# A change to a kernel

A Trainium2 kernel in raw Bass. Each change is traced through the code before it is run; then its result is given, and at the end why.

## The inputs

From the reference program:

~~~python
kernel_name = 'mk_vit_tower_d1_tok_img1024_r4_ebd50e'
~~~

The reference program's inputs, by name, type and shape:

~~~text
x: float32 [64, 3, 256, 256]
L0_tok_scharr: float32 [2, 1, 3, 3]
L0_attn_w: float32 [256]
L0_attn_u: float32 [256]
L0_attn_time_mix_k: float32 [1, 1, 256]
L0_attn_time_mix_v: float32 [1, 1, 256]
L0_attn_time_mix_r: float32 [1, 1, 256]
L0_attn_Wk: float32 [256, 256]
L0_attn_Wv: float32 [256, 256]
L0_attn_Wr: float32 [256, 256]
L0_attn_Wo: float32 [256, 256]
L0_ffn_Wg: float32 [8, 256]
L0_ffn_ln_scale: float32 [8, 256]
L0_ffn_ln_bias: float32 [8, 256]
L0_ffn_W1: float32 [8, 256, 64]
L0_ffn_b1: float32 [8, 64]
L0_ffn_W2: float32 [8, 64, 256]
L0_ffn_b2: float32 [8, 256]
~~~

## The kernel

This version passes the check below. Parts that the changes do not touch are left out, as marked.

~~~python
import concourse.bass as bass
from concourse import mybir
from contextlib import ExitStack
F32 = mybir.dt.float32
F32R = mybir.dt.float32r
BF16 = mybir.dt.bfloat16
ALU = mybir.AluOpType
ACT = mybir.ActivationFunctionType
AXIS_X = mybir.AxisListType.X
GRAY_WEIGHTS = (0.2989, 0.587, 0.114)
LN_EPS = 1e-5
NEVER = -1e38
BONUS_CAP = 40.0
MASK_OUT = -float(2 ** 40)
LOAD, GRAY, EDGE, WKV, PROJ, FFN = range(6)
# ... lines 16 to 26 stand in the diff
    def is_step(self, n):
        return isinstance(self.j, int) and UNROLL * self.j + self.u == n
    def first(self):
# ... lines 30 to 36 left out
    def count(self, stage, per_pair, k, back=0):
        v = self.j * (UNROLL * per_pair) + (per_pair * (self.u - stage - back) + k)
        return min(max(0, v), per_pair * self.pairs) if isinstance(v, int) else v
# ... lines 40 to 42 left out
def vision_layer(nc, x, scharr, w, u, time_mix_k, time_mix_v, time_mix_r, Wk, Wv, Wr, Wo,
                 Wg, ln_scale, ln_bias, W1, b1, W2, b2, out):
    B, NCOL, T, D = x.shape
    E, _, H = W1.shape
    P = 128
    PAIRS = B // 2
    HALF = T // P
    CH = D // P
    NB = HALF * 2
    NM = E * H // P
# ... lines 53 to 55 left out
    ROW_SCALE, ROW_BIAS, ROW_B1 = 10, 10 + E * CH, 10 + 2 * E * CH
    ROWS = ROW_B1 + NM
    ROW_TILE = 32
    TILES = T // ROW_TILE
    PITCH = D + 2
    IMAGE = (T + 2) * PITCH
    TAPS = 3 * ROW_TILE + 6
    X_DMAS = 10
    gray_dram = nc.dram_tensor("gray_dram", [2, 2, T + 2, PITCH], F32).ap()
    with ExitStack() as ctx:
# ... lines 66 to 87 left out
        abs_a = sb("abs_a", [P, HALF, 2 * D])
# ... lines 89 to 95 left out
        route = sb("route", [P, NB, P], BF16)
# ... lines 97 to 111 left out
        params = sb("params", [P, ROWS])
# ... lines 113 to 115 left out
        wg_t = sb("wg_t", [P, CH, ROW_TILE])
        logits_t = sb("logits_t", [P, P])
        w1_hi, w1_lo = [sb(f"w1_{n}", [P, CH, E * H], F32R) for n in ("hi", "lo")]
        b1_full = sb("b1_full", [P, NM])
        w2_sb = sb("w2_sb", [P, NM, D])
        b2_parts = sb("b2_parts", [P, D], BF16)
# ... lines 122 to 126 left out
        eps = sb("eps", [P, 2])
        descending = sb("descending", [P, E])
        scharr_dj = sb("scharr_dj", [P, 6])
        w_raw = [t[:, h:h + 2, :] for t, h in ((gate, 0), (gate, 2), (bonus, 0), (normed2, 0))]
        wg_raw = edge[3][0:E, 0, :]
        params_raw = edge[3][0:ROWS, 1, 0:P]
        b2_raw = edge[3][:, 2, :]
        b2_rest = edge[3][:, 3, :]
        b2_mid = den_state[:, 0, 0:128].bitcast(BF16)
        w1_scaled = resid[0][:, :, :].rearrange("p (a b) d -> p a (b d)", a=CH)
        late_flat = resid[3][:, :, :].rearrange("p b d -> p (b d)")
        color_w = late_flat[:, 0:6 * ROW_TILE].rearrange("p (c j r) -> p c j r", c=2, j=3)
# ... lines 139 to 150 stand in the diff
        route_ps = bank[BANK_ROUTE][:, 0:256].bitcast(BF16)
        params_ps = bank[BANK_PARAMS][:, 0:ROWS]
        wg_ps, b1_ps = bank[BANK_EXPERTS][:, 0:CH * E], bank[BANK_EXPERTS][:, 64:64 + NM * E]
        planes_in = [sem(f"planes_in{i}") for i in range(2)]
        s_outside, s_shade, s_zeros, s_scharr_all_in = [sem(n) for n in ("outside", "shade", "zeros", "scharr_all_in")]
        s_color_part = sem("color_part")
        s_params_in, s_scharr_dj_in, s_borders = sem("params_in"), sem("scharr_dj_in"), sem("borders")
        s_wo_in = sem("wo_in")
        s_w_in, s_wg_in, s_w1_in, s_w2_in = sem("w_in"), sem("wg_in"), sem("w1_in"), sem("w2_in")
        s_b2_in = sem("b2_in")
        s_cleared, s_built = sem("cleared"), sem("built")
        s_dve_setup, s_act_setup, s_pe_setup = sem("dve_setup"), sem("act_setup"), sem("pe_setup")
# ... lines 163 to 166 left out
        s_scaled = sem("scaled")
        s_edge_ps, s_abs, s_edge = sem("edge_ps"), sem("abs"), sem("edge_done")
        s_stats, s_moments, s_log_var, s_rstd = [[sem(f"{n}{i}") for i in range(2)] for n in (
            "stats", "moments", "log_var", "rstd")]
        s_shift, s_normed, s_normed_ps, s_normed_t = sem("shift"), sem("normed"), sem("normed_ps"), sem("normed_t")
        s_diff, s_mix_k, s_mix_v, s_mix_r = sem("diff"), sem("mix_k"), sem("mix_v"), sem("mix_r")
        s_k_ps, s_v_ps, s_r_ps, s_v, s_gate = sem("k_ps"), sem("v_ps"), sem("r_ps"), sem("v"), sem("gate")
# ... lines 174 to 184 left out
        s_high_k = sem("high_k")
        s_low_k = sem("low_k")
# ... lines 187 to 191 left out
        def wait(eng, semaphore, value):
            if not isinstance(value, int) or value > 0:
                eng.wait_ge(semaphore, value)
        def load_colors(eng, pair, i):
            buf, base = pair % 2, (2 * pair + i) * NCOL * T * D
            for color in range(NCOL):
                src = bass.AP(x.tensor, base + color * T * D, [[D, ROW_TILE], [ROW_TILE * D, TILES], [1, D]])
# ... lines 199 to 202 left out
            for k in range(2):
                src = bass.AP(x.tensor, base + (ROW_TILE - 1 + k) * D,
# ... lines 205 to 208 left out
        def load_rows(eng, buf, i):
            base = (2 * buf + i) * IMAGE
            for dj in range(3):
                src = bass.AP(gray_dram.tensor, base + PITCH + dj,
# ... lines 213 to 215 left out
            for k in range(2):
                src = bass.AP(gray_dram.tensor, base + k * (ROW_TILE + 1) * PITCH,
                              [[1, 3], [ROW_TILE * PITCH, TILES], [1, D]])
                first = 3 * ROW_TILE + 3 * k
# ... lines 220 to 225 stand in the diff
            for i in range(UNROLL):
                if i in setup_before:
                    setup_before[i]()
# ... lines 229 to 240 left out
        def _(sp):
            def load_plane(plane, j, c, buf):
                first = j * (UNROLL * 2) + 2 * c
                for half in range(HALF):
                    src = x[bass.ds(first, 2), plane, half * P:(half + 1) * P, :]
                    sp.dma_start(planes[buf][:, 2 * half:2 * half + 2, plane, :], src.rearrange("n p w -> p n w")
                                 ).then_inc(planes_in[buf], 16)
            def load_blue(j, c, buf):
                for half in range(HALF):
                    first = j * (UNROLL * 2) + 2 * c
# ... lines 251 to 270 stand in the diff
                    wait(sp, s_green, at.count(LOAD, 16 * HALF, 16 * HALF, back=2 + FIRST))
                    load_plane(0, at.j, at.u, b)
                    wait(sp, s_edge_ps, at.count(LOAD, 4, 4, back=3))
                    load_plane(1, at.j, at.u, b)
                    wait(sp, rows_loaded[b], at.dma_count(LOAD, X_DMAS, back=2))
                    load_blue(at.j, at.u, b)
                if at.has_later(GRAY):
                    b = at.buf(GRAY)
                    wait(sp, s_green, at.count(GRAY, 16 * HALF, 16 * HALF, back=FIRST))
                    if not at.has(LOAD):
                        wait(sp, s_edge_ps, at.count(GRAY, 4, 4, back=2))
                    if at.is_step(FIRST + GRAY):
                        sp.wait_ge(s_borders, 32)
                    for i in range(2):
                        load_rows(sp, b, i)
                if at.has(FFN):
                    b = at.buf(FFN, 4)
                    for half in range(HALF):
                        wait(sp, s_result, at.count(FFN, 2, half + 1))
                        first = at.j * (UNROLL * 2) + 2 * (at.u - FFN)
                        dst = out[bass.ds(first, 2), half * P:(half + 1) * P, :].rearrange("n p w -> p n w")
                        sp.dma_start(dst, resid[b][:, 2 * half:2 * half + 2, :]).then_inc(stored[b], 16)
            run_steps(sp, step, {3: load_later_weights})
            for i in range(4):
# ... lines 295 to 315 stand in the diff
            pool.memset(normed_t[:, :, 0:1], 0.0)
            pool.memset(max_state[:, :, 0:1], NEVER)
            for t in (fresh, decay):
                pool.memset(t[:, :, 0:1], 0.0)
            for e in range(E):
# ... lines 321 to 343 stand in the diff
                b = at.buf(GRAY)
                wait(pool, s_turn, at.count(GRAY, 2, 0, back=FIRST))
                wait(pool, blue_in[b], at.dma_count(GRAY, HALF, back=FIRST))
                wait(pool, s_scaled, at.count(GRAY, 2, 2, back=FIRST))
                pool.tensor_tensor(pool_turn[:, :], pool_turn[:, :], pool_turn[:, :], ALU.add).then_inc(s_turn, 1)
# ... lines 349 to 353 left out
                pool.tensor_tensor(pool_turn[:, :], pool_turn[:, :], pool_turn[:, :], ALU.add).then_inc(s_turn, 1)
# ... lines 355 to 359 left out
        def _(dve):
            own = [0]
            def done(ins):
                own[0] += 1
                ins.then_inc(s_dve_setup, 1)
                dve.wait_ge(s_dve_setup, own[0])
# ... lines 366 to 384 stand in the diff
                if di > 0:
                    ins.then_inc(s_color_part, 1)
                    dve.wait_ge(s_color_part, di)
                    done(dve.tensor_tensor(color_w[0:TAPS, :, :, :], color_w[0:TAPS, :, :, :],
# ... lines 389 to 397 stand in the diff
                        if di == 0:
                            ins = dve.tensor_scalar(conv_w[0:TAPS, c, :], taps[0:TAPS, di, :], weight, None, ALU.mult)
                        else:
                            ins = dve.scalar_tensor_tensor(out=conv_w[0:TAPS, c, :], in0=taps[0:TAPS, di, :],
# ... lines 402 to 404 left out
                dve.wait_ge(s_cleared, CLEARED_IDENT)
                done(dve.tensor_copy(ident_bf[:, :], ident[:, :]))
                assert own[0] == SETUP_CONV
            def setup_projections(at):
                if not at.is_step(EDGE):
                    return
                dve.wait_ge(s_built, 1)
# ... lines 412 to 416 left out
                dve.wait_ge(s_pe_setup, PE_PROJECTIONS)
# ... lines 418 to 422 left out
            def scale_weights(i, scale):
                done(dve.tensor_scalar(w_t[i][:, :, :].rearrange("p a d -> p (a d)"), bank[BANK_W[i]][:, :],
                                       scale, None, ALU.mult))
                if i in SPLIT:
# ... lines 427 to 433 stand in the diff
                    done(dve.tensor_tensor(w1_scaled[:, ct, :].rearrange("p (e h) -> p e h", e=E),
                                           w1_raw[:, ct, :].rearrange("p (e h) -> p e h", e=E),
                                           cols.unsqueeze(2).to_broadcast([P, E, H]), ALU.mult))
# ... lines 437 to 454 stand in the diff
                done(dve.tensor_tensor(b2_rest, b2_raw, b2_mid, ALU.subtract))
                done(dve.tensor_copy(b2_high[0:E, :], b2_mid[0:E, :]))
                done(dve.tensor_copy(b2_mid, b2_rest))
# ... lines 458 to 463 stand in the diff
                    return
                if half == 0:
                    wait(dve, s_abs, at.count(EDGE, 4, 2))
                elif half == 1:
                    wait(dve, s_abs, at.count(EDGE, 4, 4))
                hh = edge[at.buf(EDGE, 4)][:, 2 * half:2 * half + 2, :].rearrange("p i w -> p (i w)")
                dve.tensor_tensor(hh, hh, abs_a[:, half, :], ALU.add).then_inc(s_edge, 1)
            def edge_stats(at):
                if not at.has(EDGE):
                    return
                wait(dve, s_edge, at.count(EDGE, 2, 2))
# ... lines 475 to 484 left out
            def aggregate(i, stage, at):
                if not at.has(stage):
                    return
                for b in range(NB):
                    ins = dve.bn_aggr(moments[i][:, b, :], stats[i][:, b, :])
                ins.then_inc(s_moments[i], 1)
            def edge_shift(at):
                if not at.has(EDGE):
                    return
                wait(dve, s_rstd[0], at.count(EDGE, 1, 1))
                dve.scalar_tensor_tensor(out=neg_shift[:, :], in0=moments[0][:, :, 0], scalar=-1.0,
                                         in1=rstd[0][:, :], op0=ALU.mult, op1=ALU.mult).then_inc(s_shift, 1)
            def step_difference(at):
                if not at.has(EDGE):
                    return
                wait(dve, s_normed_t, at.count(EDGE, 2, 2))
                dve.tensor_tensor(step_diff[:, :, :], normed_t[:, :, 1:T + 1], normed_t[:, :, 0:T],
                                  ALU.subtract).then_inc(s_diff, 1)
            def mix(i, stage, mix_done, at):
# ... lines 504 to 507 left out
                for ct in range(CH):
                    seg = slice(2 * ct, 2 * ct + 2)
                    ins = dve.scalar_tensor_tensor(
# ... lines 511 to 530 left out
            def gap_of(ct, at):
                if not at.has(WKV):
                    return
                wait(dve, s_max, at.count(WKV, 2, ct + 1))
                dve.tensor_tensor(gap[:, 2 * ct:2 * ct + 2, :], pair_view(bank[BANK_K[ct]]),
                                  max_state[:, 2 * ct:2 * ct + 2, 0:T], ALU.subtract).then_inc(s_gap, 1)
            def den_scan(at):
                if not at.has(WKV):
                    return
                wait(dve, s_fresh, at.count(WKV, 1, 1))
                dve.tensor_tensor_scan(flat(den_state), flat(decay), flat(fresh), 0.0,
                                       ALU.mult, ALU.add).then_inc(s_den_state, 1)
            def fresh_values(at):
                if not at.has(WKV):
                    return
                dve.tensor_tensor(fresh[:, :, 1:T + 1], fresh[:, :, 1:T + 1], v_sb[:, :, :],
                                  ALU.mult).then_inc(s_fresh_v, 1)
            def denominator(at):
                if not at.has(WKV):
                    return
                wait(dve, s_bonus, at.count(WKV, 1, 1))
                wait(dve, s_den_state, at.count(WKV, 1, 1))
                dve.tensor_tensor(den[:, :, :], bonus[:, :, :], den_state[:, :, 0:T], ALU.add).then_inc(s_den, 1)
            def num_scan(at):
                if not at.has(WKV):
                    return
                wait(dve, s_fresh_v, at.count(WKV, 1, 1))
                dve.tensor_tensor_scan(flat(num_state), flat(decay), flat(fresh), 0.0,
                                       ALU.mult, ALU.add).then_inc(s_num_state, 1)
            def bonus_values(at):
                if not at.has(WKV):
                    return
                wait(dve, s_v, at.count(WKV, 2, 2))
                wait(dve, s_den, at.count(WKV, 1, 1))
                dve.tensor_tensor(bonus[:, :, :], bonus[:, :, :], v_sb[:, :, :], ALU.mult)
            def numerator(at):
                if not at.has(WKV):
                    return
                wait(dve, s_num_state, at.count(WKV, 1, 1))
                dve.tensor_tensor(bonus[:, :, :], bonus[:, :, :], num_state[:, :, 0:T], ALU.add)
            def gate_numerator(at):
                if not at.has(WKV):
                    return
                dve.scalar_tensor_tensor(out=bonus[:, :, :], in0=gate[:, :, :], scalar=1.0, in1=bonus[:, :, :],
                                         op0=ALU.add, op1=ALU.mult).then_inc(s_gated, 1)
            def gated_wkv(at):
                if not at.has(PROJ):
                    return
                wait(dve, s_recip, at.count(PROJ, 1, 1))
                wait(dve, s_gated, at.count(PROJ, 1, 1))
                dve.tensor_tensor(rwkv[:, :, :], bonus[:, :, :], den[:, :, :], ALU.mult).then_inc(s_rwkv, 1)
            def residual(half, at):
                if not at.has(PROJ):
                    return
                wait(dve, s_wo_ps, at.count(PROJ, 2, half + 1))
                b = at.buf(PROJ, 4)
                if half == 0:
                    wait(dve, stored[b], at.dma_count(PROJ, HALF, n=4, back=4))
# ... lines 589 to 635 left out
            def result(half, at):
                if not at.has(FFN):
                    return
# ... lines 639 to 647 stand in the diff
                rank_hits(at)
                edge_sum(0, at)
                mix(2, WKV, s_mix_r, at)
# ... lines 651 to 656 left out
                if at.has(PROJ):
                    wait(dve, s_stats[1], at.count(PROJ, 1, 1))
                edge_stats(at)
                aggregate(1, PROJ, at)
                if at.has(EDGE):
                    wait(dve, s_stats[0], at.count(EDGE, 1, 1))
                    dve.memset(tick[:, :], 0.0)
                aggregate(0, EDGE, at)
                den_scan(at)
                normalise2(at)
# ... lines 667 to 673 stand in the diff
                numerator(at)
                result(0, at)
# ... lines 676 to 681 left out
                gate_numerator(at)
                best_hits(at)
# ... lines 684 to 696 stand in the diff
            rows += [(ROW_SCALE, ln_scale.rearrange("e (r c) -> (e r) c", c=P)),
                     (ROW_BIAS, ln_bias.rearrange("e (r c) -> (e r) c", c=P)),
# ... lines 699 to 719 stand in the diff
                act.wait_ge(s_dve_setup, SETUP_PARAMS)
                act.activation(exp_w[:, :], params[:, ROW_W:ROW_W + CH], ACT.Exp).then_inc(s_act_setup, 1)
            def log_denominator(at):
                if not at.has(PROJ):
                    return
                wait(act, s_den, at.count(PROJ, 1, 1))
                act.activation(den[:, :, :], den[:, :, :], ACT.Ln).then_inc(s_log_den, 1)
            def reciprocal(at):
                if not at.has(PROJ):
                    return
                wait(act, s_log_den, at.count(PROJ, 1, 1))
                act.activation(den[:, :, :], den[:, :, :], ACT.Exp, scale=-1.0).then_inc(s_recip, 1)
            def absolute(n, at):
                if not at.has(EDGE):
# ... lines 734 to 741 stand in the diff
                b = at.buf(GRAY)
                if c == 0:
                    wait(act, planes_in[b], at.dma_count(GRAY, 2 * HALF, back=FIRST))
                act.activation(planes[b][:, :, c, :], planes[b][:, :, c, :], ACT.Copy,
                               scale=GRAY_WEIGHTS[c] / GRAY_WEIGHTS[2]).then_inc(s_scaled, 1)
            def copy_v(ct, at):
                if not at.has(WKV):
                    return
                if ct == 0:
                    wait(act, s_v_ps, at.count(WKV, 2, 1))
                act.activation(v_sb[:, 2 * ct:2 * ct + 2, :], pair_view(bank[BANK_V[ct]]), ACT.Copy).then_inc(s_v, 1)
            def fresh_arg(at):
                if not at.has(WKV):
                    return
                for ct in range(CH):
# ... lines 757 to 760 left out
            def decay_arg(at):
# ... lines 762 to 767 left out
            def decay_of(at):
                if not at.has(WKV):
                    return
                wait(act, s_decay_arg, at.count(WKV, 1, 1))
                act.activation(decay[:, :, 1:T + 1], decay[:, :, 1:T + 1], ACT.Exp, scale=-1.0)
            def fresh_of(at):
                if not at.has(WKV):
                    return
                wait(act, s_fresh_arg, at.count(WKV, 1, 1))
                act.activation(fresh[:, :, 1:T + 1], fresh[:, :, 1:T + 1], ACT.Exp, scale=-1.0).then_inc(s_fresh, 1)
            def bonus_arg(at):
# ... lines 779 to 786 left out
            def bonus_of(at):
                if not at.has(WKV):
                    return
                act.activation(bonus[:, :, :], bonus[:, :, :], ACT.Exp, bias=cap[:, :], scale=-1.0).then_inc(s_bonus, 1)
# ... lines 791 to 815 left out
            def gate_of(ct, at):
                if not at.has(WKV):
                    return
                wait(act, s_r_ps, at.count(WKV, 2, ct + 1))
                act.activation(gate[:, 2 * ct:2 * ct + 2, :], pair_view(bank[BANK_R[ct]]), ACT.Tanh, scale=0.5
                               ).then_inc(s_gate, 1)
# ... lines 822 to 839 left out
            def copy_normed(ct, at):
                if not at.has(EDGE):
                    return
                wait(act, s_normed_ps, at.count(EDGE, 2, ct + 1))
                act.activation(normed_t[:, 2 * ct:2 * ct + 2, 1:T + 1], pair_view(bank[BANK_NORMED[ct]]),
                               ACT.Copy).then_inc(s_normed_t, 1)
            def high_part(i, stage, high_done, at):
                if not at.has(stage):
                    return
                if i == 0:
                    wait(act, s_mix_k, at.count(stage, 1, 1))
                act.activation(part_hi[i][:, :, :], mixed[i][:, :, :], ACT.Copy).then_inc(high_done, 1)
            def copy_logits(at):
                if not at.has(FFN):
# ... lines 854 to 868 stand in the diff
                absolute(3, at)
                bonus_arg(at)
# ... lines 871 to 882 left out
                copy_v(1, at)
                copy_normed2_high(0, at)
# ... lines 885 to 891 stand in the diff
                copy_normed(1, at)
                copy_normed2_high(1, at)
# ... lines 894 to 896 left out
            act.wait_ge(s_built, 1)
            run_steps(act, step, {3: lambda: act.wait_ge(s_dve_setup, SETUP_PROJECTIONS),
                                  5: lambda: act.wait_ge(s_dve_setup, SETUP_ALL)})
        @block.tensor
        def _(pe):
# ... lines 902 to 910 left out
            pe.wait_ge(s_dve_setup, SETUP_FIRST)
            def setup_projections(at):
                if not at.is_step(EDGE):
                    return
                pe.wait_ge(s_cleared, CLEARED_IDENT)
                pe.wait_ge(s_params_in, 16 * 8)
                pe.transpose(params_ps, params_raw, ident[0:ROWS, 0:ROWS]).then_inc(s_pe_setup, 1)
                pe.wait_ge(s_w_in, 48)
                for i in range(3):
                    ins = transposed_weights(i)
                ins.then_inc(s_pe_setup, 1)
            def before_projections():
# ... lines 923 to 929 stand in the diff
                pe.wait_ge(s_wo_in, 16)
                transposed_weights(3)
# ... lines 932 to 934 left out
                pe.wait_ge(s_w1_in, 32)
                for m in range(NM):
                    for ct in range(CH):
# ... lines 938 to 953 stand in the diff
                half, c = divmod(n, 2)
# ... lines 955 to 965 stand in the diff
                            ins = pe.matmul(sums[ROW_TILE * q:ROW_TILE * (q + 1), :, to:to + width],
                                            color_w[0:TAPS, c, dj, :], rows[:, q, :, of:of + width],
# ... lines 968 to 979 left out
            def project_k(ct, at):
# ... lines 981 to 988 left out
            def project_v(ct, at):
                if not at.has(WKV):
                    return
                if ct == 1:
                    wait(pe, s_abs, at.count(WKV, 4, 4, back=-1))
                project(1, ct, bank[BANK_V[ct]], s_v_ps)
# ... lines 995 to 1081 left out
            def transpose_logits(at):
# ... lines 1083 to 1085 left out
                pe.transpose(bank[BANK_LOGITS][:, 0:P], logits_t[:, :], ident[:, :]).then_inc(s_logits, 1)
            def second_layer(half, at):
# ... lines 1088 to 1091 left out
                elif half == 1:
                    wait(pe, s_gate, at.count(FFN, 2, 2, back=-2))
                for i in range(2):
                    ps = bank[BANK_Y[half]][:, i * D:(i + 1) * D]
                    rows = slice(half * P, (half + 1) * P)
                    for m in range(NM):
# ... lines 1098 to 1104 stand in the diff
                transpose_logits(at)
                convolve(2, at)
                project_k(0, at)
# ... lines 1108 to 1117 left out
                project_v(1, at)
                mask_out(at)
                project_r(0, at)
# ... lines 1121 to 1134 stand in the diff
_OUTS = [((64, 256, 256), 'float32')]
def kernel(**inputs):
    import numpy as _np
# ... lines 1138 to 1153 left out
~~~

## The check

Each version is built for the chip and then run in the instruction-level simulator with its race detector on. The run must end, and the outputs must be finite and agree with the reference within bounds. A version can fail by a data race, a semaphore race, a deadlock, NaN or inf, wrong values, a read of memory that it has not written, or a refusal by the build. The simulator fills memory that was never written with NaN and refuses most reads of bytes that still belong to an earlier tile.

## Change 1, to the kernel above

~~~diff
--- before.py
+++ after.py
@@ -16,11 +16,12 @@
 UNROLL = 4
 FIRST = 2
 SPLIT = (0,)
-WARM_UP = 6
-SETUP_FIRST, SETUP_PARAMS, SETUP_PROJECTIONS, SETUP_CONV, SETUP_W1, SETUP_ALL = 3, 4, 10, 15, 19, 29
+WARM_UP = 8
+SETUP_FIRST, SETUP_CONV, SETUP_B2, SETUP_PARAMS, SETUP_PROJECTIONS, SETUP_W1, SETUP_OUTPUT, SETUP_ALL = (
+    3, 8, 15, 16, 22, 26, 27, 29)
 PE_PARAMS, PE_PROJECTIONS, PE_EXPERTS = 1, 2, 3
 MASKED = 3
-CLEARED_TAPS, CLEARED_IDENT, CLEARED_B2, CLEARED_ALL = 4, 6, 7, 18
+CLEARED_B2, CLEARED_TAPS, CLEARED_IDENT, CLEARED_ALL = 1, 5, 7, 17
 class Step:
     def __init__(self, j, u, pairs):
         self.j, self.u, self.pairs = j, u, pairs
@@ -139,12 +140,14 @@
         color_part = late_flat[:, 6 * ROW_TILE:12 * ROW_TILE].rearrange("p (c j r) -> p c j r", c=2, j=3)
         scharr_all = late_flat[:, 12 * ROW_TILE:12 * ROW_TILE + 18]
         shade = late_flat[:, 12 * ROW_TILE + 18:12 * ROW_TILE + 19]
+        scharr_shaded = late_flat[:, 12 * ROW_TILE + 19:12 * ROW_TILE + 37]
         zeros = resid[2][:, :, :].rearrange("p b d -> p (b d)")[:, 0:2 * (T + 1)]
         zero_pairs = zeros[0:4, :]
         w1_raw = hidden[:, 0:2, :, :].rearrange("p a b c -> p a (b c)")
         bank = [ctx.enter_context(nc.psum_tensor(f"bank{i}", [P, 512], F32)) for i in range(8)]
         BANK_EDGE, BANK_WO, BANK_K, BANK_V, BANK_R = (1, 7, 2, 4), (6, 2), (1, 5), (3, 4), (3, 2)
         BANK_HIDDEN, BANK_NORMED2, BANK_Y, BANK_NORMED = (0, 6, 7, 1), (3, 6), (0, 2), (7, 1)
+        BANK_SECOND_EDGE = (2, 4, 7, 0)
         BANK_LOGITS_T, BANK_LOGITS, BANK_ROUTE = 0, 5, 2
         BANK_W, BANK_PARAMS, BANK_EXPERTS = (0, 5, 6, 6), 3, 0
         logits = bank[BANK_LOGITS][:, 0:P].rearrange("p (b e) -> p b e", b=NB)[:, :, 0:E]
@@ -220,6 +223,8 @@
                 eng.dma_start(rows_in[buf][first:first + 3, :, i, :], src).then_inc(rows_loaded[buf], 16)
         def gray_rows(buf, half):
             return gray_dram[buf, :, 1 + half * P:1 + (half + 1) * P, 1:D + 1].rearrange("i p w -> p i w")
+        def edge_bank(n, at):
+            return bank[(BANK_SECOND_EDGE if at.is_step(EDGE + 1) else BANK_EDGE)[n]]
         def pair_view(ps):
             return ps[:, :].rearrange("p (i w) -> p i w", i=2)
         def run_steps(eng, step, setup_before={}):
@@ -251,20 +256,24 @@
                     src = x[bass.ds(first, 2), 2, half * P:(half + 1) * P, :]
                     sp.dma_start(gray_rows(buf, half), src.rearrange("n p w -> p n w")).then_inc(blue_in[buf], 16)
             load_colors(sp, 0, 0)
-            load_colors(sp, 1, 0)
-            for src, dst in zip((Wk, Wv), w_raw):
+            for ct in range(CH):
+                sp.dma_start(w1_raw[:, ct, :].rearrange("p (e h) -> p e h", e=E),
+                             W1[:, ct * P:(ct + 1) * P, :].rearrange("e p h -> p e h")).then_inc(s_w1_in, 16)
+            for src, dst in zip((Wk, Wv, Wr), w_raw):
                 sp.dma_start(dst, src.rearrange("(a p) c -> p a c", p=P)).then_inc(s_w_in, 16)
+            for i in range(2):
+                load_colors(sp, 1, i)
             def load_later_weights():
-                for ct in range(CH):
-                    sp.dma_start(w1_raw[:, ct, :].rearrange("p (e h) -> p e h", e=E),
-                                 W1[:, ct * P:(ct + 1) * P, :].rearrange("e p h -> p e h")).then_inc(s_w1_in, 16)
-                sp.wait_ge(s_cleared, CLEARED_B2)
-                for i in range(3):
-                    sp.dma_start(b2_raw[32 * i:32 * i + E, :], b2).then_inc(s_b2_in, 16)
                 sp.dma_start(w_raw[3], Wo.rearrange("(a p) c -> p a c", p=P)).then_inc(s_wo_in, 16)
                 sp.dma_start(wg_raw, Wg).then_inc(s_wg_in, 16)
                 sp.dma_start(w2_sb[:, :, :], W2.rearrange("e h d -> (e h) d").rearrange("(m p) d -> p m d", p=P)
                              ).then_inc(s_w2_in, 16)
+                sp.wait_ge(s_zeros, 1)
+                sp.dma_start(bass.AP(gray_dram.tensor, 0, [[IMAGE, 4], [(T + 1) * PITCH + 1, 2], [1, T + 1]]),
+                             zero_pairs[:, 0:T + 1].unsqueeze(1).to_broadcast([4, 2, T + 1])).then_inc(s_borders, 16)
+                sp.dma_start(bass.AP(gray_dram.tensor, D + 1, [[IMAGE, 4], [PITCH, T + 1], [1, 2]]),
+                             zero_pairs.rearrange("p (t k) -> p t k", k=2),
+                             allow_slow_non_contiguous=True).then_inc(s_borders, 16)
             def step(at):
                 if at.has_later(LOAD):
                     b = at.buf(LOAD)
@@ -295,21 +304,22 @@
                 sp.wait_ge(stored[i], 16 * HALF * PAIRS // 4)
         @block.gpsimd
         def _(pool):
+            pool.memset(b2_raw, 0.0).then_inc(s_cleared, 1)
             pool.memset(taps[:, :, :], 0.0).then_inc(s_cleared, 1)
-            pool.wait_ge(s_cleared, 1)
+            pool.wait_ge(s_cleared, 2)
             for di in range(3):
                 for dj in range(3):
                     rows = slice(ROW_TILE * dj, ROW_TILE * (dj + 1))
                     pool.affine_select(out=taps[rows, di, :], in_=taps[rows, di, :], compare_op=ALU.not_equal,
                                        fill=1.0, base=1 - di, pattern=[[-1, ROW_TILE]], channel_multiplier=1)
             pool.memset(taps[3 * ROW_TILE:TAPS, 2, ROW_TILE - 1:ROW_TILE], 1.0).then_inc(s_cleared, 1)
-            pool.wait_ge(s_cleared, 2)
+            pool.wait_ge(s_cleared, 3)
             pool.memset(taps[3 * ROW_TILE:3 * ROW_TILE + 3, 2, ROW_TILE - 1:ROW_TILE], 0.0).then_inc(s_cleared, 1)
-            pool.wait_ge(s_cleared, 3)
+            pool.wait_ge(s_cleared, 4)
             pool.memset(taps[3 * ROW_TILE:3 * ROW_TILE + 3, 0, 0:1], 1.0).then_inc(s_cleared, 1)
             pool.wait_ge(s_cleared, CLEARED_TAPS)
             pool.memset(ident[:, :], 0.0).then_inc(s_cleared, 1)
-            pool.wait_ge(s_cleared, 5)
+            pool.wait_ge(s_cleared, 6)
             pool.affine_select(out=ident[:, :], in_=ident[:, :], compare_op=ALU.not_equal, fill=1.0,
                                base=0, pattern=[[-1, P]], channel_multiplier=1).then_inc(s_cleared, 1)
             pool.memset(pool_turn[:, :], 0.0)
@@ -321,23 +331,22 @@
                 pool.memset(descending[:, e:e + 1], float(E - e))
             pool.memset(cap[:, :], BONUS_CAP)
             pool.memset(eps[:, 0:1], LN_EPS)
-            pool.memset(eps[:, 1:2], LN_EPS * LN_EPS).then_inc(s_built, 1)
-            pool.memset(b2_raw, 0.0).then_inc(s_cleared, 1)
+            pool.memset(eps[:, 1:2], LN_EPS * LN_EPS)
+            pool.memset(b2_parts[:, :], 0.0)
+            pool.memset(wg_t[:, :, :], 0.0)
+            pool.memset(route[:, :, :], 0.0).then_inc(s_built, 1)
             pool.memset(mask_rows[:, :], MASK_OUT).then_inc(s_cleared, 1)
-            pool.wait_ge(s_cleared, CLEARED_B2 + 1)
+            pool.wait_ge(s_cleared, CLEARED_IDENT + 1)
             for g in range(NM):
                 rows = slice(32 * g, 32 * (g + 1))
                 pool.affine_select(out=mask_rows[rows, :], in_=mask_rows[rows, :], compare_op=ALU.is_ge, fill=0.0,
                                    base=0, pattern=[[1, E * H]], channel_multiplier=-H).then_inc(s_cleared, 1)
-                pool.wait_ge(s_cleared, CLEARED_B2 + 2 + 2 * g)
+                pool.wait_ge(s_cleared, CLEARED_IDENT + 2 + 2 * g)
                 pool.affine_select(out=mask_rows[rows, :], in_=mask_rows[rows, :], compare_op=ALU.is_ge, fill=0.0,
                                    base=H - 1, pattern=[[-1, E * H]], channel_multiplier=H).then_inc(s_cleared, 1)
-                pool.wait_ge(s_cleared, CLEARED_B2 + 3 + 2 * g)
+                pool.wait_ge(s_cleared, CLEARED_IDENT + 3 + 2 * g)
             pool.tensor_scalar(mask_rows[:, :], mask_rows[:, :], -1.0, MASK_OUT, ALU.mult, ALU.add
                                ).then_inc(s_cleared, 1)
-            pool.memset(b2_parts[:, :], 0.0)
-            pool.memset(wg_t[:, :, :], 0.0)
-            pool.memset(route[:, :, :], 0.0).then_inc(s_cleared, 1)
             def step(at):
                 if not at.has_later(GRAY):
                     return
@@ -366,19 +375,20 @@
             for b in range(2):
                 dve.memset(rows_in[b][3 * ROW_TILE:TAPS, 0, :, :], 0.0).then_inc(s_outside, 1)
                 dve.memset(rows_in[b][3 * ROW_TILE:TAPS, TILES - 1, :, :], 0.0).then_inc(s_outside, 1)
-            dve.memset(zeros, 0.0).then_inc(s_zeros, 1)
+                if b == 0:
+                    dve.memset(zeros, 0.0).then_inc(s_zeros, 1)
             for color in range(NCOL):
                 dve.memset(shade[ROW_TILE * color:ROW_TILE * (color + 1), :], GRAY_WEIGHTS[color])
             for n in range(6):
                 dve.memset(shade[3 * ROW_TILE:TAPS - n, :], GRAY_WEIGHTS[2 - n % 3]).then_inc(s_shade, 1)
                 dve.wait_ge(s_shade, n + 1)
             dve.wait_ge(s_scharr_all_in, 16)
-            done(dve.tensor_scalar(scharr_all[0:TAPS, :], scharr_all[0:TAPS, :], shade[0:TAPS, :], 0.5,
+            done(dve.tensor_scalar(scharr_shaded[0:TAPS, :], scharr_all[0:TAPS, :], shade[0:TAPS, :], 0.5,
                                    ALU.mult, ALU.mult))
             dve.wait_ge(s_cleared, CLEARED_TAPS)
             for di in range(3):
                 for c in range(2):
-                    weights = scharr_all[0:TAPS, 9 * c + 3 * di:9 * c + 3 * di + 3]
+                    weights = scharr_shaded[0:TAPS, 9 * c + 3 * di:9 * c + 3 * di + 3]
                     ins = dve.tensor_tensor((color_w if di == 0 else color_part)[0:TAPS, c, :, :],
                                             taps[0:TAPS, di, :].unsqueeze(1).to_broadcast([TAPS, 3, ROW_TILE]),
                                             weights.unsqueeze(2).to_broadcast([TAPS, 3, ROW_TILE]), ALU.mult)
@@ -389,9 +399,12 @@
                                            color_part[0:TAPS, :, :, :], ALU.add))
             assert own[0] == SETUP_FIRST
             def setup_conv():
-                dve.wait_ge(s_scharr_dj_in, 80)
-                done(dve.tensor_scalar(scharr_dj[0:TAPS, :], scharr_dj[0:TAPS, :], 0.5 * GRAY_WEIGHTS[2], None,
-                                       ALU.mult))
+                for dj in range(3):
+                    rows = slice(ROW_TILE * dj, ROW_TILE * (dj + 1))
+                    dve.tensor_scalar(scharr_dj[rows, :], scharr_all[rows, dj::3], 0.5 * GRAY_WEIGHTS[2], None, ALU.mult)
+                dve.wait_ge(s_scharr_dj_in, 32)
+                done(dve.tensor_scalar(scharr_dj[3 * ROW_TILE:TAPS, :], scharr_dj[3 * ROW_TILE:TAPS, :],
+                                       0.5 * GRAY_WEIGHTS[2], None, ALU.mult))
                 for di in range(3):
                     for c in range(2):
                         weight = scharr_dj[0:TAPS, 3 * c + di:3 * c + di + 1]
@@ -427,7 +440,6 @@
                     done(dve.tensor_copy(w_hi[i][:, :, :], w_t[i][:, :, :]))
                     done(dve.tensor_tensor(w_lo[i][:, :, :], w_t[i][:, :, :], w_hi[i][:, :, :].bitcast(F32), ALU.subtract))
             def setup_first_layer():
-                setup_conv()
                 dve.wait_ge(s_w1_in, 32)
                 for ct in range(CH):
                     cols = params[:, ROW_SCALE + ct:ROW_BIAS:CH]
@@ -437,18 +449,8 @@
                 done(dve.tensor_copy(w1_hi[:, :, :], w1_scaled))
                 done(dve.tensor_tensor(w1_lo[:, :, :], w1_scaled, w1_hi[:, :, :].bitcast(F32), ALU.subtract))
                 assert own[0] == SETUP_W1
-            def setup_rest():
-                dve.wait_ge(s_pe_setup, PE_EXPERTS)
-                dve.wait_ge(s_cleared, CLEARED_ALL)
-                scale_weights(3, 0.5)
-                done(dve.tensor_copy(wg_t[:, :, 0:E], wg_ps.rearrange("p (c e) -> p c e", c=CH)))
-                for m in range(NM):
-                    for i in range(2):
-                        rows = slice(64 * i, 64 * i + 64)
-                        col = m * E + 2 * m + i
-                        ins = dve.tensor_tensor(b1_full[rows, m:m + 1], b1_ps[rows, col:col + 1],
-                                                params[rows, ROW_B1 + m:ROW_B1 + m + 1], ALU.add)
-                done(ins)
+            def setup_b2():
+                dve.wait_ge(s_built, 1)
                 dve.wait_ge(s_b2_in, 48)
                 b2_high = b2_parts[:, :]
                 done(dve.tensor_copy(b2_mid, b2_raw))
@@ -458,6 +460,20 @@
                 done(dve.tensor_copy(b2_high[32:32 + E, :], b2_mid[32:32 + E, :]))
                 done(dve.tensor_tensor(b2_rest, b2_rest, b2_mid, ALU.subtract))
                 done(dve.tensor_copy(b2_high[64:64 + E, :], b2_rest[64:64 + E, :]))
+                assert own[0] == SETUP_B2
+            def setup_output():
+                dve.wait_ge(s_pe_setup, PE_EXPERTS)
+                scale_weights(3, 0.5)
+                assert own[0] == SETUP_OUTPUT
+            def setup_rest():
+                done(dve.tensor_copy(wg_t[:, :, 0:E], wg_ps.rearrange("p (c e) -> p c e", c=CH)))
+                for m in range(NM):
+                    for i in range(2):
+                        rows = slice(64 * i, 64 * i + 64)
+                        col = m * E + 2 * m + i
+                        ins = dve.tensor_tensor(b1_full[rows, m:m + 1], b1_ps[rows, col:col + 1],
+                                                params[rows, ROW_B1 + m:ROW_B1 + m + 1], ALU.add)
+                done(ins)
                 assert own[0] == SETUP_ALL
             def edge_sum(half, at):
                 if not at.has(EDGE):
@@ -639,9 +655,56 @@
                 wait(dve, s_y_ps, at.count(FFN, 2, half + 1))
                 total = resid[at.buf(FFN, 4)][:, 2 * half:2 * half + 2, :]
                 dve.tensor_tensor(total, pair_view(bank[BANK_Y[half]]), total, ALU.add).then_inc(s_result, 1)
+            def first_two_pairs(at, after):
+                edge_sum(0, at)
+                setup_b2()
+                edge_sum(1, at)
+                edge_stats(at)
+                dve.wait_ge(s_stats[0], 1)
+                aggregate(0, EDGE, at)
+                edge_shift(at)
+                setup_projections(at)
+                step_difference(at)
+                mix(0, EDGE, s_mix_k, at)
+                mix(1, EDGE, s_mix_v, at)
+                low_part(0, EDGE, s_low_k, at)
+                mix(2, WKV, s_mix_r, after)
+                edge_sum(0, after)
+                edge_sum(1, after)
+            def first_state(at, after):
+                running_max(0, at)
+                gap_of(0, at)
+                running_max(1, at)
+                gap_of(1, at)
+                edge_stats(at)
+                dve.wait_ge(s_stats[0], 2)
+                aggregate(0, EDGE, at)
+                setup_first_layer()
+                den_scan(at)
+                edge_shift(at)
+                denominator(at)
+                bonus_values(at)
+                fresh_values(at)
+                num_scan(at)
+                setup_output()
+                numerator(at)
+                gate_numerator(at)
+                gated_wkv(after)
+                step_difference(at)
+                mix(0, EDGE, s_mix_k, at)
+                mix(1, EDGE, s_mix_v, at)
+                low_part(0, EDGE, s_low_k, at)
+                setup_rest()
             def step(at):
+                if at.is_step(EDGE):
+                    first_two_pairs(at, Step(0, WKV, PAIRS))
+                    return
+                if at.is_step(WKV):
+                    first_state(at, Step(1, PROJ - UNROLL, PAIRS))
+                    return
                 running_max(0, at)
-                gated_wkv(at)
+                if not at.is_step(PROJ):
+                    gated_wkv(at)
                 gap_of(0, at)
                 running_max(1, at)
                 gap_of(1, at)
@@ -667,7 +730,6 @@
                 denominator(at)
                 bonus_values(at)
                 edge_shift(at)
-                setup_projections(at)
                 fresh_values(at)
                 num_scan(at)
                 normed2_low(0, at)
@@ -684,13 +746,13 @@
                 normed2_low(1, at)
             def flat(t):
                 return t[:, :, :].rearrange("p s t -> p (s t)")
-            run_steps(dve, step, {3: setup_first_layer, 4: setup_rest})
+            setup_conv()
+            run_steps(dve, step)
         @block.scalar
         def _(act):
             act.dma_start(scharr_all[0:TAPS, :], bass.AP(scharr.tensor, 0, [[0, TAPS], [1, 18]])
                           ).then_inc(s_scharr_all_in, 16)
             load_colors(act, 0, 1)
-            load_colors(act, 1, 1)
             rows = [(ROW_W, w.rearrange("(r c) -> r c", c=P)), (ROW_U, u.rearrange("(r c) -> r c", c=P))]
             rows += [(r, t.rearrange("a b (r c) -> (a b r) c", c=P))
                      for r, t in zip(ROW_TM, (time_mix_k, time_mix_v, time_mix_r))]
@@ -699,21 +761,13 @@
                      (ROW_B1, b1.rearrange("e h -> (e h)").rearrange("(r c) -> r c", c=P))]
             for r, src in rows:
                 act.dma_start(params_raw[r:r + src.shape[0], :], src).then_inc(s_params_in, 16)
-            act.dma_start(w_raw[2], Wr.rearrange("(a p) c -> p a c", p=P)).then_inc(s_w_in, 16)
-            for dj in range(3):
-                act.dma_start(scharr_dj[ROW_TILE * dj:ROW_TILE * (dj + 1), :],
-                              bass.AP(scharr.tensor, dj, [[0, ROW_TILE], [3, 6], [1, 1]]),
-                              allow_slow_non_contiguous=True).then_inc(s_scharr_dj_in, 16)
             for k in range(2):
                 act.dma_start(scharr_dj[3 * ROW_TILE + 3 * k:3 * ROW_TILE + 3 * k + 3, :],
                               bass.AP(scharr.tensor, 0, [[1, 3], [3, 6], [1, 1]]),
                               allow_slow_non_contiguous=True).then_inc(s_scharr_dj_in, 16)
-            act.wait_ge(s_zeros, 1)
-            act.dma_start(bass.AP(gray_dram.tensor, 0, [[IMAGE, 4], [(T + 1) * PITCH + 1, 2], [1, T + 1]]),
-                          zero_pairs[:, 0:T + 1].unsqueeze(1).to_broadcast([4, 2, T + 1])).then_inc(s_borders, 16)
-            act.dma_start(bass.AP(gray_dram.tensor, D + 1, [[IMAGE, 4], [PITCH, T + 1], [1, 2]]),
-                          zero_pairs.rearrange("p (t k) -> p t k", k=2),
-                          allow_slow_non_contiguous=True).then_inc(s_borders, 16)
+            act.wait_ge(s_cleared, CLEARED_B2)
+            for i in range(3):
+                act.dma_start(b2_raw[32 * i:32 * i + E, :], b2).then_inc(s_b2_in, 16)
             def decay_rate(at):
                 if not at.is_step(EDGE):
                     return
@@ -734,8 +788,10 @@
                     return
                 wait(act, s_edge_ps, at.count(EDGE, 4, n + 1))
                 half, c = divmod(n, 2)
+                if at.is_step(EDGE + 1) and c == 0:
+                    act.wait_ge(s_edge, half + 1)
                 total = edge[at.buf(EDGE, 4)][:, 2 * half:2 * half + 2, :].rearrange("p i w -> p (i w)")
-                act.activation((abs_a[:, half, :], total)[c], bank[BANK_EDGE[n]][:, :], ACT.Abs).then_inc(s_abs, 1)
+                act.activation((abs_a[:, half, :], total)[c], edge_bank(n, at)[:, :], ACT.Abs).then_inc(s_abs, 1)
             def scaled(c, at):
                 if not at.has_later(GRAY):
                     return
@@ -854,15 +910,56 @@
                     return
                 wait(act, s_logits_ps, at.count(FFN, 1, 1))
                 act.activation(logits_t[:, :], bank[BANK_LOGITS_T][:, 0:P], ACT.Copy).then_inc(s_logits_t, 1)
+            def first_two_pairs(at, after):
+                for n in range(4):
+                    absolute(n, at)
+                reciprocal_std(0, EDGE, at)
+                normalise(at)
+                decay_rate(at)
+                absolute(0, after)
+                absolute(1, after)
+                copy_normed(0, at)
+                copy_normed(1, at)
+            def first_state(at, after):
+                high_part(0, WKV, s_high_k, at)
+                absolute(2, at)
+                absolute(3, at)
+                scaled(0, at)
+                scaled(1, at)
+                copy_v(0, at)
+                bonus_arg(at)
+                decay_arg(at)
+                fresh_arg(at)
+                decay_of(at)
+                fresh_of(at)
+                copy_v(1, at)
+                bonus_of(at)
+                reciprocal_std(0, EDGE, at)
+                normalise(at)
+                log_denominator(after)
+                reciprocal(after)
+                gate_of(0, at)
+                gate_of(1, at)
+                copy_normed(0, at)
+                copy_normed(1, at)
+                act.preload_act_table_set("natural_log_exp_and_others")
             def step(at):
                 if at.u == 0 and at.first():
                     act.preload_act_table_set("natural_log_exp_and_others")
-                log_denominator(at)
+                if at.is_step(EDGE):
+                    first_two_pairs(at, Step(0, WKV, PAIRS))
+                    return
+                if at.is_step(WKV):
+                    first_state(at, Step(1, PROJ - UNROLL, PAIRS))
+                    return
+                if not at.is_step(PROJ):
+                    log_denominator(at)
                 copy_logits(at)
                 high_part(0, WKV, s_high_k, at)
                 absolute(0, at)
                 absolute(1, at)
-                reciprocal(at)
+                if not at.is_step(PROJ):
+                    reciprocal(at)
                 scaled(0, at)
                 scaled(1, at)
                 absolute(2, at)
@@ -885,7 +982,6 @@
                 gelu(2, at)
                 gelu(3, at)
                 normalise(at)
-                decay_rate(at)
                 gate_of(1, at)
                 copy_normed2(0, at)
                 copy_normed(0, at)
@@ -923,7 +1019,7 @@
                 pe.wait_ge(s_dve_setup, SETUP_PROJECTIONS)
             def experts_ready(at):
                 if at.is_step(PROJ):
-                    pe.wait_ge(s_dve_setup, SETUP_ALL)
+                    pe.wait_ge(s_dve_setup, SETUP_OUTPUT)
             def setup_experts(at):
                 if not at.is_step(WKV):
                     return
@@ -938,16 +1034,18 @@
                         ins = pe.matmul(b1_ps[:, m * E:(m + 1) * E], w1_raw[:, ct, m * P:(m + 1) * P],
                                         params[:, ROW_BIAS + ct:ROW_B1:CH], start=(ct == 0), stop=(ct == CH - 1))
                 ins.then_inc(s_pe_setup, 1)
-            def before_gray():
-                pe.wait_ge(s_dve_setup, SETUP_CONV)
             def before_experts():
                 pe.wait_ge(s_w2_in, 16)
                 pe.wait_ge(s_cleared, CLEARED_ALL)
+                pe.wait_ge(s_dve_setup, SETUP_ALL)
             def convolve(n, at):
                 if not at.has(EDGE):
                     return
                 if n == 0:
                     wait(pe, rows_loaded[at.buf(EDGE)], at.dma_count(EDGE, X_DMAS))
+                if at.is_step(EDGE + 1):
+                    pe.wait_ge(*((s_abs, 3), (s_abs, 4), (s_normed_t, 1), (s_dve_setup, SETUP_PARAMS + 1))[n])
+                elif n == 0:
                     wait(pe, s_normed_t, at.count(EDGE, 2, 2, back=1))
                 elif n == 2:
                     wait(pe, s_result, at.count(EDGE, 2, 2, back=4))
@@ -955,11 +1053,11 @@
                 rows = rows_in[at.buf(EDGE)][0:TAPS, 4 * half:4 * half + 4, :, :]
                 if at.has_later(EDGE):
                     for q in range(4):
-                        ins = pe.matmul(bank[BANK_EDGE[n]][ROW_TILE * q:ROW_TILE * (q + 1), :],
+                        ins = pe.matmul(edge_bank(n, at)[ROW_TILE * q:ROW_TILE * (q + 1), :],
                                         conv_w[0:TAPS, c, :], rows[:, q, :, :].rearrange("p i w -> p (i w)"),
                                         start=True, stop=True)
                 else:
-                    sums = pair_view(bank[BANK_EDGE[n]])
+                    sums = pair_view(edge_bank(n, at))
                     for dj, to, of in ((1, 0, 0), (0, 1, 0), (2, 0, 1)):
                         width = D - (dj != 1)
                         for q in range(4):
@@ -1098,7 +1196,33 @@
                         pe.matmul(ps, hidden[:, m, i, rows], w2_sb[:, m, :], start=(m == 0), stop=False)
                     ins = pe.matmul(ps, route_t[:, i, rows], b2_parts[:, :], start=False, stop=True)
                 ins.then_inc(s_y_ps, 1)
+            def first_two_pairs(at, after):
+                for n in range(4):
+                    convolve(n, at)
+                setup_projections(at)
+                convolve(0, after)
+                convolve(1, after)
+                transpose_normed(0, at)
+                transpose_normed(1, at)
+                convolve(2, after)
+                convolve(3, after)
+            def first_state(at):
+                for ct in range(CH):
+                    project_k(ct, at)
+                for ct in range(CH):
+                    project_v(ct, at)
+                for ct in range(CH):
+                    project_r(ct, at)
+                setup_experts(at)
+                transpose_normed(0, at)
+                transpose_normed(1, at)
             def step(at):
+                if at.is_step(EDGE):
+                    first_two_pairs(at, Step(0, WKV, PAIRS))
+                    return
+                if at.is_step(WKV):
+                    first_state(at)
+                    return
                 route_logits(at)
                 convolve(0, at)
                 convolve(1, at)
@@ -1121,14 +1245,12 @@
                 first_layer(3, at)
                 transpose_normed2(0, at)
                 project_r(1, at)
-                setup_experts(at)
                 transpose_normed2(1, at)
                 second_layer(0, at)
-                setup_projections(at)
                 transpose_normed(0, at)
                 transpose_normed(1, at)
                 second_layer(1, at)
-            run_steps(pe, step, {3: before_projections, 4: before_gray, 5: before_experts})
+            run_steps(pe, step, {3: before_projections, 5: before_experts})
 _INS = ['x', 'L0_tok_scharr', 'L0_attn_w', 'L0_attn_u', 'L0_attn_time_mix_k', 'L0_attn_time_mix_v',
         'L0_attn_time_mix_r', 'L0_attn_Wk', 'L0_attn_Wv', 'L0_attn_Wr', 'L0_attn_Wo', 'L0_ffn_Wg',
         'L0_ffn_ln_scale', 'L0_ffn_ln_bias', 'L0_ffn_W1', 'L0_ffn_b1', 'L0_ffn_W2', 'L0_ffn_b2']
~~~

### Trace

1. Hunks in order.
- Constants: `WARM_UP` 8, new SETUP_* and CLEARED_* values.
- Views: `scharr_shaded` in resid[3], and `BANK_SECOND_EDGE = (2, 4, 7, 0)`.
- `edge_bank` helper.
- SP: W1 and Wr load early, both pair-1 colour loads move here, and the borders DMAs move to `load_later_weights`.
- Pool: `b2_raw` is cleared first; b2_parts, wg_t and route are cleared before `s_built`.
- DVE: zeros earlier, shaded scharr out of place, scharr_dj built from scharr_all, setup split into conv, b2, output and rest; special steps 2 and 3.
- ACT: b2 DMAs, special steps `first_two_pairs` and `first_state`.
- PE: `convolve` waits for step 3, `before_gray` removed, `SETUP_OUTPUT` and `SETUP_ALL` waits, special steps.

2. Do the setup counts agree? `SETUP_FIRST` 3. `setup_conv` spans five dones (the old 10 to 15), giving 8. `setup_b2` has seven `done` calls, giving 15. `setup_projections` had seven (old 3 to 10), giving PARAMS 16 and PROJECTIONS 22. First layer four: 26. `scale_weights(3, 0.5)` has one, because 3 is not in SPLIT: 27. wg_t and b1: 29. All agree, and the asserts hold.

3. Do the Pool counts agree? b2 1, taps 2, then 3, 4, 5 = TAPS; ident 6, 7; mask 8; two each for g in 0..3 make 16; tensor_scalar 17 = ALL. The loop waits are 9, 10, ... as needed. b2_parts, wg_t and route are now covered by `s_built`, which `setup_b2` waits for. Counts are sound.

4. Are the scharr bytes right? Column 9c+3di+dj of scharr_all, sliced `dj::3`, gives six elements at 3c+di, the layout the old DMA made. scharr_all stays unscaled because the shaded copy goes to columns 403..420 of resid[3]'s 1024. The DMA rows 96..101 are waited for with `s_scharr_dj_in, 32`, matching two DMAs. The operands are 32-partition SBUF slices starting at 0, 32, 64. Correct.

5. Is the b2 staging ordered? Memset, then ACT `wait_ge(s_cleared, CLEARED_B2)`, then three DMAs, then DVE `s_b2_in, 48`. b2_mid lies in den_state, first written by `den_scan` in step 3 on the same DVE. b2_rest is edge[3], used only from pair 3. Closed.

6. Can SP block at the borders? `s_zeros` comes from an early DVE memset. The DMAs are issued before step 3, whose body waits `s_borders, 32` before the first `load_rows`. No cycle.

7. Banks of step 2 into pair 1's convolutions. n=0 uses bank 2, last holding pair 0's n=2, guarded by `(s_abs, 3)`. n=1 uses bank 4, guarded by `(s_abs, 4)`. n=2 uses bank 7, holding normed ct 0, guarded by `(s_normed_t, 1)`. n=3 uses bank 0, holding Wk's transpose, guarded by s_dve_setup 17. Whether done number 17 is the scale of W 0 depends on lines 412 to 422, which are left out; it stays open.

8. Is abs_a overwritten early? `absolute(0, after)` waits `s_edge` 1 and `absolute(2)` waits `s_edge` 2, so the earlier `edge_sum` of each half has read it. Good.

9. Is there a cycle in step 2? ACT's `absolute(0, after)` needs PE convolve 0, after PE `setup_projections`, which needs DMAs only. `decay_rate` needs DVE 16, which follows `edge_shift`, fed by ACT's `reciprocal_std` before it. PE convolve 2 needs ACT's `copy_normed(0)`, which precedes it. DVE's `edge_sum(1, after)` needs s_abs 8; ACT gives it after `high_part`, which needs only mix_k, already made. No deadlock appears.

10. Step 3 on PE: k0, k1 (banks 1, 5), v0, v1 (banks 3, 4), r0, r1 (banks 3, 2). `project_v(1)` waits `s_abs` 4·(3-3+1)+4 = 8, so bank 4's edge sum has been read before v1 writes it. That direction is ordered.

11. The other direction on bank 4: does ACT read v1 only after PE wrote it? The printed `copy_v` has `if ct == 0: wait(act, s_v_ps, at.count(WKV, 2, 1))`, which is 1, and no wait at all for ct 1. So `copy_v(1)` needs an earlier ACT wait that implies PE passed `project_v(1)`. `gate_of(0)` waits `s_r_ps` 1, and `project_r(0)` follows `project_v(1)` on PE, whose matmuls complete in order according to the Trainium skill's TensorE page, so a prior `gate_of(0)` would supply it.

12. Where was `gate_of(0)` before? The old step shows `copy_v(1, at)` at line 883, and lines 884 to 891 show only `gate_of(1, at)` after it. `gate_of(0)` must therefore most likely sit in the omitted lines 871 to 882, ahead of `copy_v(1)`. The generic step keeps that cover.

13. The new `first_state` on ACT runs `copy_v(0)`, `bonus_arg`, `decay_arg`, `fresh_arg`, `decay_of`, `fresh_of`, `copy_v(1)`, `bonus_of`, `reciprocal_std`, `normalise`, the logarithm pair, then `gate_of(0)`. Both gates now come later. Could another wait imply s_v_ps 2? `decay_of` and `fresh_of` wait on ACT's own results. The argument functions are partly omitted, but they read `gap`; `gap_of` waits `s_max`, from K. DVE's V consumer `bonus_values` waits `s_v` 2, downstream of this copy. `high_part` and `absolute` precede v1. No printed line orders v1's write before this read.

14. Consequence: PE writes bank 4 for v1 while ACT may read it, all four quadrants. The Trainium skill's PSUM page says an engine read against a TensorE write on the same bank and quadrant is a collision and is not arbitrated. Even when timing happens to separate them, nothing orders them for a race detector.

15. Remaining places. `setup_experts` writes bank 0 after `project_v(1)` waited abs 8, so pair 1's n=3 sum is read; bank 6 is covered by SETUP_PROJECTIONS. `transpose_normed(1)` writes bank 1 after ACT's `normalise`, which follows, through `edge_shift`, the K reads of DVE. In step 4 `convolve(0)` waits s_normed_t 4, which follows both gates and `copy_v(1)`, covering banks 1, 2, 4, 7. `gated_wkv(after)` waits 4+(0-4)+1 = 1, correct, and step 4 skips the repeat. The step-5 FFN uses of bank 0 wait for `SETUP_ALL`.

16. Weighing: counts, setup staging and bank handovers mostly close. The unguarded `copy_v(1)` in `first_state` is the strongest fault, with the bank 0 threshold 17 as a weaker open point of the same kind. An omitted wait in an argument function could still save it, but nothing printed suggests one. The forecast is an unordered PSUM access between PE's v1 projection and ACT's copy.

Verdict before the run: it fails with a data race (chance of passing: 24 in 100).

### Result

The version failed with a data race.

~~~text
PsumBankConflict: PSUM bank conflict (core 0): Activation READ(bank4) and the earlier PE WRITE(bank4) both use PSUM bank 4, partitions 0-31, and nothing orders them: the earlier instruction is PE instruction #141 and engine Activation is only synchronized with PE instructions through #139.
Prior Instruction I-3135 :  PE Matmult out=[dt.float32@bank4_set:[[512, 128], [1, 512]]] in=[dt.float32@mixed_v_set+512:[[1024, 128], [1, 512]], dt.float32@w_v_t_set+384:[[512, 128], [1, 128]]] start_tensor_calc=False stop_tensor_calc=True tile_size=(128, 128) tile_position=(0, 0)  update:S[v_ps]++1
Current Instruction I-2100 : ACT Activation out=[dt.float32@v_sb_set+512:[[1024, 128], [1, 512]]] in=[dt.float32@bank4_set:[[512, 128], [1, 512]], 0, 1, 0] func=ActivationFunctionType.Copy  update:S[v]++1
~~~

## Trying a fix

Step 13 found it: PE #141 is `project_v(1)` on bank 4, the ACT read is `copy_v(1)`, whose synchronisation reaches only #139. It must wait for `s_v_ps` 2. Likewise, `gate_numerator(at)` lacks cover for `gate` and the adjacent `numerator`; it moves behind `step_difference` and the mixes.

~~~diff
--- before.py
+++ after.py
@@ -689,9 +689,9 @@
                 setup_output()
                 numerator(at)
-                gate_numerator(at)
-                gated_wkv(after)
                 step_difference(at)
                 mix(0, EDGE, s_mix_k, at)
                 mix(1, EDGE, s_mix_v, at)
+                gate_numerator(at)
+                gated_wkv(after)
                 low_part(0, EDGE, s_low_k, at)
                 setup_rest()
@@ -804,6 +804,5 @@
                 if not at.has(WKV):
                     return
-                if ct == 0:
-                    wait(act, s_v_ps, at.count(WKV, 2, 1))
+                wait(act, s_v_ps, at.count(WKV, 2, ct + 1))
                 act.activation(v_sb[:, 2 * ct:2 * ct + 2, :], pair_view(bank[BANK_V[ct]]), ACT.Copy).then_inc(s_v, 1)
             def fresh_arg(at):
~~~

`copy_v(1)` now waits for count 2. `step_difference` waits for `s_normed_t` 4, which ACT gives after both gates, so the moved `gate_numerator` follows them; the likely `s_diff` wait in `mix` covers `numerator`. No printed producer of those waits needs `s_gated`, so no cycle appears. The left-out waits of `mix`, `project_r` and the argument functions remain the main risk of another hidden race. Chance of passing: 70 in 100.

The patched version passed the check.

The run confirms the wait for `s_v_ps` 2, which cures the bank 4 race; it was not run on a chip. The moved gate product was never tested alone. That it lacked cover, and that `mix` now covers `numerator` through `s_diff`, rests partly on left-out lines. The move orders more than the gates need: a wait for `s_gate` 2 would cover them, though the read of `bonus` after `numerator` would still need a wait of its own. It gives up the change's gate product and `gated_wkv` ahead of the mixes.

## Why change 1 failed

A reader of another engine's write needs, on its own engine, a wait that implies that write. The message applies this to PSUM, and the Trainium skill's PSUM page requires two engines on one bank and quadrant to be kept in order. Before the change, likely `gate_of(0, at)` in left-out lines protected the copy.

A chip would be exposed too: the page says a collision is not arbitrated and corrupts reads, and a copy that ran early would take old bank contents.

The trace in hindsight. The forecast was right, by the real cause. Steps 10, 11 and 13 decided it.

Step 9 is false where it says `setup_projections` "needs DMAs only": PE also has `pe.wait_ge(s_cleared, CLEARED_IDENT)`, a Pool count of 7. No cycle follows.

Step 12 guessed at left-out lines for `gate_of(0)`. Step 7's threshold 17 rested on left-out lines; the patched version keeps it, so the check found no race there. Step 13 saw the late gates but did not follow them to `gate_numerator`, which prints no `s_gate` wait; the patched version moves that call behind `step_difference`. That likely second race was not reported in the failing run.

To carry over. When calls on one engine are reordered for a special step, list each reader whose wait is skipped (here `copy_v` with ct 1) or never printed (here `gate_numerator`), find the earlier wait on that engine that covered it, and check that it still comes first.
